# A change to a kernel

A Trainium2 kernel in Tile for eight cores. Each change is traced through the code before it is run; then its result is given, and at the end why.

## The inputs

From the reference program:

~~~python
kernel_name = 'mk_perceiver_d1_seqx_r8_75bda9'
~~~

The reference program's inputs, by name, type and shape, before any split over the cores:

~~~text
x: bfloat16 [16, 64, 128]
ctx_1024: bfloat16 [16, 1601, 128]
L0_xattn_ln1_g: bfloat16 [128]
L0_xattn_ln1_b: bfloat16 [128]
L0_xattn_ln2_g: bfloat16 [128]
L0_xattn_ln2_b: bfloat16 [128]
L0_xattn_Wq: bfloat16 [128, 1024]
L0_xattn_Wkv: bfloat16 [128, 2048]
L0_xattn_Wo: bfloat16 [1024, 128]
L0_attn_Wq: bfloat16 [256, 128]
L0_attn_Wk: bfloat16 [256, 128]
L0_attn_Wv: bfloat16 [256, 128]
L0_attn_Wo: bfloat16 [128, 256]
L0_attn_lq1: bfloat16 [16, 8]
L0_attn_lk1: bfloat16 [16, 8]
L0_attn_lq2: bfloat16 [16, 8]
L0_attn_lk2: bfloat16 [16, 8]
L0_attn_rms_scale: bfloat16 [16]
L0_ffn_gate_w: bfloat16 [8, 128]
L0_ffn_gate_b: bfloat16 [8]
L0_ffn_expert_w: bfloat16 [8, 128, 128]
L0_ffn_expert_b: bfloat16 [8, 128]
~~~

## The kernel

This version passes the check below. Parts that the changes do not touch are left out, as marked.

~~~python
from concourse import mybir
from concourse.kernels.custom_comms.mesh import tile_mesh_allgather_device
BF = mybir.dt.bfloat16
F32 = mybir.dt.float32
ACT = mybir.ActivationFunctionType
OP = mybir.AluOpType
AX = mybir.AxisListType
CORES = ("core_a", "core_b", "hbm")
D = 128
H = 16
DH = 64
NQ = 64
NKEY = 1601
NT = 13
EPS = 1e-5
def input_shard_spec():
    return {"x": (CORES, None, None), "ctx_1024": (CORES, None, None)}
class Kern:
    def __init__(self, tc, ins, outs, const, work, psum):
        self.tc, self.nc, self.ins, self.outs = tc, tc.nc, ins, outs
        self.const, self.work, self.psum = const, work, psum
    def ps(self, tag, dtype=F32):
        cols = 512 if dtype == F32 else 1024
        bufs = {"s": 3, "m": 2}.get(tag, 1)
        return self.psum.tile([128, cols], dtype, name="ps_" + tag, tag=tag, bufs=bufs)
    def load_first(self):
        nc, c, ins = self.nc, self.const, self.ins
        self.ones_f = c.tile([128, 128], BF, name="ones_f")
        nc.vector.memset(self.ones_f[:], 1.0)
        self.ident = c.tile([128, 128], BF, name="ident")
        nc.gpsimd.affine_select(
            self.ident[:], self.ones_f[:], pattern=[[1, 128]], base=0, channel_multiplier=-1,
            compare_op=OP.is_equal, fill=0.0,
        )
        self.xt = c.tile([128, D], BF, name="xt")
        self.col = c.tile([128, 4], BF, name="col")
        self.wkv = c.tile([128, 2048], BF, name="wkv")
        self.wq = c.tile([128, 1024], BF, name="wq")
        self.cx = [c.tile([128, 12, D], BF, name=f"cx{b}") for b in range(2)]
        self.gb = c.tile([128, 2, D], BF, name="gb")
        self.tl = c.tile([128, D], BF, name="tl")
        self.lo = [c.tile([128, D], BF, name=f"lo{b}") for b in range(2)]
        def colload(eng, i, k):
            eng.dma_start(out=self.col[:, i : i + 1], in_=ins["L0_xattn_" + k][:].unsqueeze(1))
        nc.sync.dma_start(out=self.xt[:], in_=ins["x"][:, :, :].rearrange("b q d -> (b q) d"))
        colload(nc.scalar, 0, "ln2_g")
        colload(nc.scalar, 1, "ln2_b")
        nc.sync.dma_start(out=self.wkv[:, 0:1024], in_=ins["L0_xattn_Wkv"][:, 0:1024])
        nc.sync.dma_start(out=self.wq[:], in_=ins["L0_xattn_Wq"][:, :])
        self.load_ctx(0, 0, 4)
        self.load_ctx(0, 4, 8)
        self.load_ctx(0, 8, 12)
        nc.scalar.preload_act_table_set("natural_log_exp_and_others")
        colload(nc.gpsimd, 2, "ln1_g")
        colload(nc.gpsimd, 3, "ln1_b")
        for i, k in enumerate(("ln1_g", "ln1_b")):
            nc.gpsimd.dma_start(
                out=self.gb[:, i, :],
                in_=ins["L0_xattn_" + k][:].unsqueeze(0).to_broadcast([128, D]),
            )
        self.colf = c.tile([128, 4], F32, name="colf")
        nc.gpsimd.tensor_scalar(self.colf[:, 0:1], self.col[:, 0:1], (1.0 + EPS) ** -0.5, None, OP.mult)
        nc.gpsimd.tensor_copy(self.colf[:, 1:2], self.col[:, 1:2])
        nc.gpsimd.tensor_copy(self.colf[:, 2:4], self.col[:, 2:4])
        ctx = ins["ctx_1024"]
        nc.sync.dma_start(out=self.tl[64:128, :], in_=ctx[0, 1536:1600, :])
        nc.sync.dma_start(out=self.tl[0:64, :], in_=ctx[1, 1536:1600, :])
        for b in range(2):
            nc.gpsimd.memset(self.lo[b][:], 0.0)
        for b in range(2):
            nc.sync.dma_start(
                out=self.lo[b][:].rearrange("(g r) d -> g r d", g=4)[:, 0, :],
                in_=ctx[b, 1600:1601, :].to_broadcast([4, D]),
            )
        for k in range(3):
            self.load_ctx(1, 4 * k, 4 * k + 4)
    def load_ctx(self, b, t0, t1):
        self.nc.sync.dma_start(
            out=self.cx[b][:, t0:t1, :],
            in_=self.ins["ctx_1024"][b, 0:1536, :].rearrange("(p t) d -> p t d", t=12)[:, t0:t1, :],
        )
    def load_rest(self):
        nc, c, ins = self.nc, self.const, self.ins
        nc.sync.dma_start(out=self.wkv[:, 1024:2048], in_=ins["L0_xattn_Wkv"][:, 1024:2048])
        self.wo = c.tile([128, 8, D], BF, name="wo")
        nc.sync.dma_start(out=self.wo[:], in_=ins["L0_xattn_Wo"][:, :].rearrange("(a p) c -> p a c", p=128))
        self.aw = c.tile([128, 3, 2, D], BF, name="aw")
        for i, k in enumerate(("Wq", "Wk", "Wv")):
            nc.sync.dma_start(
                out=self.aw[:, i], in_=ins["L0_attn_" + k][:, :].rearrange("(t p) c -> p t c", p=128)
            )
        self.awo = c.tile([128, 256], BF, name="awo")
        nc.sync.dma_start(out=self.awo[:], in_=ins["L0_attn_Wo"][:, :])
        self.lam = c.tile([128, 4, 128], BF, name="lam")
        for i, k in enumerate(("lq1", "lk1", "lq2", "lk2")):
            nc.sync.dma_start(
                out=self.lam[:, i, :],
                in_=ins["L0_attn_" + k][:, :].rearrange("h d -> (h d)").unsqueeze(0).to_broadcast([128, 128]),
            )
        self.rms = c.tile([128, 16], BF, name="rms")
        nc.sync.dma_start(
            out=self.rms[:], in_=ins["L0_attn_rms_scale"][:].unsqueeze(0).to_broadcast([128, 16])
        )
        self.ew = c.tile([128, 8, D], BF, name="ew")
        nc.sync.dma_start(out=self.ew[:], in_=ins["L0_ffn_expert_w"][:, :, :].rearrange("e d o -> d e o"))
        self.gw = c.tile([8, D], BF, name="gw")
        nc.sync.dma_start(out=self.gw[:], in_=ins["L0_ffn_gate_w"][:, :])
        self.eb = c.tile([8, D], BF, name="eb")
        nc.sync.dma_start(out=self.eb[:], in_=ins["L0_ffn_expert_b"][:, :])
        self.gbb = c.tile([128, 8], BF, name="gbb")
        nc.sync.dma_start(out=self.gbb[:], in_=ins["L0_ffn_gate_b"][:].unsqueeze(0).to_broadcast([128, 8]))
    def consts(self):
        nc, c = self.nc, self.const
        self.eps = c.tile([128, 2], F32, name="eps")
        nc.vector.memset(self.eps[:, 0:1], EPS)
        nc.vector.memset(self.eps[:, 1:2], EPS * EPS / (1.0 + EPS))
        warm = self.ps("a0")
        for i in range(26):
            nc.tensor.matmul(warm[:, 0:128], self.ones_f[:], self.ones_f[:], start=True, stop=True)
    def late_consts(self):
        nc, c = self.nc, self.const
        zer = c.tile([128, 512], BF, name="zer")
        nc.gpsimd.memset(zer[:], 0.0)
        self.neg = c.tile([128, 512], BF, name="neg")
        for b in range(2):
            sl = slice(64 * b, 64 * b + 64)
            nc.gpsimd.affine_select(
                self.neg[sl, :], zer[sl, :], pattern=[[0, 8], [1, 64]], base=0, channel_multiplier=-1,
                compare_op=OP.is_ge, fill=-1e30,
            )
        self.j2 = c.tile([128, 64], BF, name="j2")
        nc.gpsimd.tensor_copy(self.j2[0:64, :], self.ident[0:64, 0:64])
        nc.gpsimd.tensor_copy(self.j2[64:128, :], self.ident[64:128, 64:128])
        self.blk = c.tile([128, 128], BF, name="blk")
        sel1 = c.tile([128, 128], BF, name="sel1")
        sixt = c.tile([128, 128], BF, name="sixt")
# ... lines 137 to 145 left out
        prod = c.tile([128, 2, 128], F32, name="lamprod")
        nc.gpsimd.tensor_tensor(prod[:], self.lam[:, 0:4:2, :], self.lam[:, 1:4:2, :], OP.mult)
        dots = c.tile([128, 32], F32, name="lamdots")
        nc.vector.reduce_sum(dots[:], prod[:].rearrange("p a (h d) -> p (a h) d", d=8), axis=AX.X)
        le = c.tile([128, 32], F32, name="lame")
        nc.scalar.activation(le[:], dots[:], ACT.Exp)
        self.coef = c.tile([128, 16], F32, name="coef")
        nc.vector.memset(self.coef[0:64, :], 1.0)
        nc.vector.scalar_tensor_tensor(
            self.coef[64:128, :], le[64:128, 16:32], -0.8, le[64:128, 0:16], OP.add, OP.subtract
        )
    def head(self):
        nc, c, w = self.nc, self.const, self.work
        self.xl = [c.tile([128, NT, 130], BF, name=f"xl{b}") for b in range(2)]
        self.kT = [c.tile([128, NT, 128], BF, name=f"kT{b}") for b in range(2)]
        self.xlo = [c.tile([128, 4, 130], BF, name=f"xlo{b}") for b in range(2)]
        self.kTlo = [c.tile([128, 32], BF, name=f"kTlo{b}") for b in range(2)]
        self.Q = [c.tile([128, 16, 64], BF, name=f"Q{b}") for b in range(2)]
        self.lT = c.tile([128, 128], BF, name="lT")
        self.wkT = c.tile([128, 8, 128], BF, name="wkT")
        self.qT = [c.tile([128, 8, 64], BF, name=f"qT{b}") for b in range(2)]
        self.lch = {}
        st = w.tile([128, 6], F32, name="stl")
        nc.vector.bn_stats(st[:], self.xt[:])
        mv = w.tile([128, 2], F32, name="mvl")
        nc.vector.bn_aggr(mv[:], st[:])
        rs = w.tile([128, 1], F32, name="rsl")
        self.rstd(rs[:], mv[:, 1:2], 1)
        lh = w.tile([128, D], BF, name="lh")
        nc.vector.tensor_scalar(lh[:], self.xt[:], mv[:, 0:1], rs[:], OP.subtract, OP.mult)
        wf = self.wkT[:].rearrange("p a b -> p (a b)")
        pw = [self.ps("s", BF), self.ps("s", BF)]
        def wk_tr(hp):
            nc.tensor.transpose(
                pw[hp // 4][:, (hp % 4) * 128 : (hp % 4) * 128 + 128], self.wkv[:, hp * 128 : hp * 128 + 128],
                self.ident[:],
            )
        pl = self.ps("m", BF)
        nc.tensor.transpose(pl[:, 0:128], lh[:], self.ident[:])
        for hp in range(4):
# ... lines 186 to 190 left out
        for hp in range(4, 8):
            wk_tr(hp)
        nc.scalar.activation(wf[:, 512:1024], pw[1][:, 0:512], ACT.Copy, scale=0.125)
        pq = [self.ps("a0"), self.ps("a1")]
        for hp in range(8):
            nc.tensor.matmul(
                pq[hp // 4][:, (hp % 4) * 64 : (hp % 4) * 64 + 64], self.wq[:, hp * 128 : hp * 128 + 128],
                self.lT[:, 0:64], start=True, stop=True,
            )
        key = (0, 0)
        self.stats_of(key, self.chunk_src(0, 0))
        self.bn(key, 0)
        self.bn(key, 1)
        qf = self.qT[0][:].rearrange("p a b -> p (a b)")
        nc.vector.tensor_copy(qf[:, 0:256], pq[0][:, 0:256])
        nc.scalar.copy(qf[:, 256:512], pq[1][:, 0:256])
        self.bn(key, 2)
        self.bn(key, 3)
        self.aggr(key)
        ph = [self.ps("a2"), self.ps("s")]
        for hp in range(8):
            for i in range(2):
                self.absorb(ph[i][:, 64 * hp : 64 * hp + 64], 0, i, hp)
        self.rstd_of(key)
        self.norm_of(key, 0, 1)
        nc.scalar.copy(self.Q[0][:, 0:8, :].rearrange("p h q -> p (h q)"), ph[0][:])
        nc.vector.tensor_copy(self.Q[0][:, 8:16, :].rearrange("p h q -> p (h q)"), ph[1][:])
        xh = self.lch[key, "x"]
        p0 = self.ps("m", BF)
        nc.tensor.transpose(p0[:, 0:128], xh[:, 0, :], self.ident[:])
        nc.scalar.activation(
            self.kT[0][:, 0, :], p0[:, 0:128], ACT.Identity, bias=self.colf[:, 3:4], scale=self.colf[:, 2:3]
        )
        pq1 = self.ps("a0")
        for hp in range(8):
            nc.tensor.matmul(
                pq1[:, hp * 64 : hp * 64 + 64], self.wq[:, hp * 128 : hp * 128 + 128],
                self.lT[:, 64:128], start=True, stop=True,
            )
        self.norm_of(key, 1, 4)
        p1 = self.ps("m", BF)
        for i in range(1, 4):
            nc.tensor.transpose(p1[:, i * 128 : i * 128 + 128], xh[:, i, :], self.ident[:])
        self.kcol(self.kT[0][:, 1:4, :].rearrange("p a b -> p (a b)"), p1[:, 128:512])
        self.affine(self.xl[0][:, 0:4, 0:128], xh[:], 4, nc.vector)
        nc.vector.tensor_copy(self.qT[1][:].rearrange("p a b -> p (a b)"), pq1[:])
    def absorb(self, out, b, i, hp):
        sl = slice(64 * i, 64 * i + 64)
        self.nc.tensor.matmul(out, self.wkT[sl, hp, :], self.qT[b][sl, hp, :], start=True, stop=True)
    def queries_b1(self, i):
        pm = self.ps("m")
        for hp in range(8):
            self.absorb(pm[:, 64 * hp : 64 * hp + 64], 1, i, hp)
        self.nc.vector.tensor_copy(
            self.Q[1][:, 8 * i : 8 * i + 8, :].rearrange("p h q -> p (h q)"), pm[:]
        )
    def keys_fill(self):
        nc = self.nc
        for b in range(2):
            nc.gpsimd.memset(self.xl[b][:, :, 128:129], 1.0)
            nc.gpsimd.memset(self.xlo[b][:], 0.0)
            for g in range(4):
                nc.gpsimd.memset(self.xlo[b][32 * g : 32 * g + 1, g, 128:129], 1.0)
    def stats_of(self, key, srcs):
        w = self.work
        mv = w.tile([128, 4, 2], F32, name="mv", bufs=4)
        st = w.tile([128, 4, 6], F32, name="st4", bufs=3)
        rs = w.tile([128, 4], F32, name="rs", bufs=4)
        self.lch[key] = [srcs, mv, rs, st]
        return len(srcs)
    def bn(self, key, i):
        srcs, mv, rs, st = self.lch[key]
        self.nc.vector.bn_stats(st[:, i, :], srcs[i])
    def aggr(self, key):
        srcs, mv, rs, st = self.lch[key]
        n = len(srcs)
        for i in range(n):
            self.nc.vector.bn_aggr(mv[:, i, :], st[:, i, :])
    def rstd_of(self, key):
        srcs, mv, rs, st = self.lch[key]
        self.rstd(rs[:, 0 : len(srcs)], mv[:, 0 : len(srcs), 1])
    def rstd(self, out, var, e=0):
        nc = self.nc
        lnv = self.work.tile([128, 4], F32, name="lnv", bufs=3)
        n = out.shape[-1]
        nc.scalar.activation(lnv[:, 0:n], var, ACT.Ln, bias=self.eps[:, e : e + 1])
        nc.scalar.activation(out, lnv[:, 0:n], ACT.Exp, scale=-0.5)
    def all_stats(self, key, srcs):
        for i in range(self.stats_of(key, srcs)):
            self.bn(key, i)
        self.aggr(key)
    def norm_of(self, key, i0=0, i1=None):
        nc, w = self.nc, self.work
        srcs, mv, rs, st = self.lch[key]
        if i0 == 0:
            self.lch[key, "x"] = w.tile([128, 4, D], BF, name="xh", bufs=4)
        xh = self.lch[key, "x"]
        for i in range(i0, len(srcs) if i1 is None else i1):
            nc.vector.tensor_scalar(xh[:, i, :], srcs[i], mv[:, i, 0:1], rs[:, i : i + 1], OP.subtract, OP.mult)
    def chunk_src(self, b, t0):
        return [self.cx[b][:, t, :] for t in range(t0, t0 + 4)]
    def kcol(self, out, in_):
        self.nc.vector.tensor_scalar(out, in_, self.colf[:, 2:3], self.colf[:, 3:4], OP.mult, OP.add)
    def affine(self, dst, xh, n, eng):
        w = self.work
        xg = w.tile([128, 4, D], BF, name="xg", bufs=3)
        g = self.gb[:, 0, :].unsqueeze(1).to_broadcast([128, n, D])
        bb = self.gb[:, 1, :].unsqueeze(1).to_broadcast([128, n, D])
        eng.tensor_tensor(xg[:, 0:n, :], xh, g, OP.mult)
        eng.tensor_tensor(dst, xg[:, 0:n, :], bb, OP.add)
    def chunk_A(self, b, t0, eng):
        self.affine(self.xl[b][:, t0 : t0 + 4, 0:128], self.lch[(b, t0), "x"][:], 4, eng)
    def chunk_T(self, b, t0):
        xh = self.lch[(b, t0), "x"]
        pt = self.lch[(b, t0), "p"] = self.ps("m", BF)
        for i in range(4):
            self.nc.tensor.transpose(pt[:, i * 128 : i * 128 + 128], xh[:, i, :], self.ident[:])
    def chunk_E(self, b, t0):
        self.kcol(self.kT[b][:, t0 : t0 + 4, :].rearrange("p a b -> p (a b)"), self.lch[(b, t0), "p"][:, 0:512])
    def tail_A(self):
        nc, w = self.nc, self.work
        xh = self.lch["tail", "x"]
        xg = w.tile([128, 4, D], BF, name="xt3")
        self.affine(xg[:, 0:3, :], xh[:, 0:3, :], 3, nc.gpsimd)
        for b in range(2):
            ts = slice(64 - 64 * b, 128 - 64 * b)
            nc.gpsimd.tensor_copy(self.xl[b][ts, 12, 0:128], xg[ts, 0, :])
            for g in range(4):
                nc.gpsimd.tensor_copy(
                    self.xlo[b][32 * g : 32 * g + 1, g, 0:128], xg[32 * g : 32 * g + 1, 1 + b, :]
                )
            ls = slice(64 * b, 64 * b + 64)
            nc.gpsimd.tensor_copy(self.kT[b][:, 12, ls], self.lT[:, ls])
    def tail_T(self):
        nc = self.nc
        xh = self.lch["tail", "x"]
        pt = self.lch["tail", "p"] = self.ps("m", BF)
        for i in range(3):
            nc.tensor.transpose(pt[:, i * 128 : i * 128 + 128], xh[:, i, :], self.ident[:])
        nc.tensor.transpose(pt[:, 384:512], self.lT[:], self.ident[:])
    def tail_E(self):
        nc = self.nc
        pt = self.lch["tail", "p"]
        for b in range(2):
            tc_ = 64 - 64 * b
            ls = slice(64 * b, 64 * b + 64)
            self.kcol(self.kT[b][:, 12, tc_ : tc_ + 64], pt[:, tc_ : tc_ + 64])
            self.kcol(self.kTlo[b][:], pt[:, 128 + 128 * b : 129 + 128 * b].to_broadcast([128, 32]))
            nc.vector.tensor_copy(self.xl[b][ls, 12, 0:128], pt[ls, 384:512])
    def scores(self, b, t, h):
        nc = self.nc
        Qf = self.Q[b][:].rearrange("p h q -> p (h q)")
        ps = self.ps("s")
        if t == "lo":
            for g in range(4):
                nc.tensor.matmul(
                    ps[32 * g : 32 * g + 32, 0:256], self.kTlo[b][:], Qf[:, 256 * g : 256 * g + 256],
                    start=True, stop=True, tile_position=(0, 32 * g),
                )
            p = self.work.tile([128, 256], BF, name="plo", bufs=2)
            nc.scalar.activation(p[:], ps[:, 0:256], ACT.Exp)
            return p
        nc.tensor.matmul(ps[:], self.kT[b][:, t, :], Qf[:, 512 * h : 512 * h + 512], start=True, stop=True)
        p = self.work.tile([128, 512], BF, name="pT", bufs=10)
        nc.scalar.activation(p[:], ps[:], ACT.Exp)
        return p
    def pv(self, b, t, p, h, first, last):
        nc = self.nc
        if first and h == 0:
            self.acc = [self.ps(f"a{k}") for k in range(3)]
        for j in range(4 * h, 4 * h + 4):
            if t == "lo":
                lhsT, rhs = p[0][:, 128 * (j % 2) : 128 * (j % 2) + 128], self.xlo[b][:, j // 2, 0:129]
            else:
                lhsT, rhs = p[h][:, 128 * (j % 4) : 128 * (j % 4) + 128], self.xl[b][:, t, 0:129]
            nc.tensor.matmul(
                self.acc[j // 3][:, (j % 3) * 129 : (j % 3) * 129 + 129], lhsT, rhs,
                start=(first and j % 3 == 0), stop=last, skip_group_check=True,
            )
    def drain_acc(self, b):
        nc, w = self.nc, self.work
        a = self.a = w.tile([128, 8, D], BF, name="aN", bufs=2)
        n = (3, 3, 2)
        v = [self.acc[k][:, 0 : n[k] * 129].rearrange("p (j e) -> p j e", e=129) for k in range(3)]
        r = w.tile([128, 8], F32, name="rA", bufs=2)
        def recip(k):
            nc.vector.reciprocal(r[:, 3 * k : 3 * k + n[k]], v[k][:, :, 128])
        def mul(k):
            nc.vector.tensor_tensor(
                a[:, 3 * k : 3 * k + n[k], :], v[k][:, :, 0:128],
                r[:, 3 * k : 3 * k + n[k]].unsqueeze(2).to_broadcast([128, n[k], 128]), OP.mult,
            )
        if b == 0:
            for k in range(3):
                recip(k)
                mul(k)
        else:
            recip(0)
            recip(1)
            mul(0)
            recip(2)
            mul(2)
            for j in range(3):
                nc.scalar.activation(a[:, 3 + j, :], v[1][:, j, 0:128], ACT.Copy, scale=r[:, 3 + j : 4 + j])
    def out_proj_T(self, b, h):
        nc, w = self.nc, self.work
        if h == 0:
            self.aT = w.tile([128, 1024], BF, name="aT", bufs=2)
        pt = self.ps("m", BF)
        for j in range(4):
            nc.tensor.transpose(pt[:, j * 128 : j * 128 + 128], self.a[:, 4 * h + j, :], self.ident[:])
        dst = self.aT[:, 512 * h : 512 * h + 512]
        if b == 1 and h == 1:
            nc.scalar.copy(dst, pt[:, 0:512])
        else:
            nc.vector.tensor_copy(dst, pt[:, 0:512])
    def out_proj(self, b):
        nc = self.nc
        po = self.ps("m")
        ob = po[64 * b : 64 * b + 64, 0:128]
        for h in range(16):
            nc.tensor.matmul(
                ob, self.aT[:, 64 * h : 64 * h + 64], self.M[:, h, :], start=(h == 0), stop=(h == 15)
            )
        sl = slice(64 * b, 64 * b + 64)
        nc.vector.tensor_tensor(self.x1[sl, :], ob, self.xt[sl, :], OP.add)
    def cross_attention(self):
        nc = self.nc
        steps = [(0, t) for t in range(NT)] + [(0, "lo")]
        steps += [(1, t) for t in range(4)] + [(1, "lo")] + [(1, t) for t in range(4, NT)]
        n0 = 14
        first = {0, n0}
        last = {n0 - 1, len(steps) - 1}
        def S(b, t0):
            return lambda: self.all_stats((b, t0), self.chunk_src(b, t0))
        def N(b, t0, eng=None):
            def f():
                self.norm_of((b, t0))
                if eng is not None:
                    self.chunk_A(b, t0, eng)
            return f
        def T(b, t0):
            return lambda: self.chunk_T(b, t0)
        def E(b, t0):
            return lambda: self.chunk_E(b, t0)
        g = nc.gpsimd
        def R(b, t0):
            return lambda: self.rstd_of((b, t0))
        def tail_S():
            self.all_stats("tail", [self.tl[:], self.lo[0][:], self.lo[1][:]])
        def tail_N():
            self.rstd_of("tail")
            self.norm_of("tail")
            self.tail_A()
        def A(b, t0, eng):
            return lambda: self.chunk_A(b, t0, eng)
        extra = {
            0: [S(0, 4), R(0, 4)],
            1: [N(0, 4), T(0, 4)],
            2: [S(0, 8), E(0, 4), A(0, 4, nc.vector)],
            3: [R(0, 8), tail_S],
            4: [N(0, 8, g)],
            5: [T(0, 8), tail_N],
            6: [E(0, 8), S(1, 0)],
            7: [self.tail_T, R(1, 0)],
            8: [self.tail_E, lambda: self.queries_b1(0)],
            9: [N(1, 0, g), S(1, 4)],
            10: [T(1, 0), R(1, 4), lambda: self.queries_b1(1)],
            11: [E(1, 0), N(1, 4, g)],
            12: [T(1, 4), S(1, 8)],
            13: [E(1, 4), R(1, 8)],
            14: [N(1, 8, g)],
            15: [self.fold_v_T],
            16: [self.fold_v_E],
            17: [T(1, 8), lambda: self.out_proj_T(0, 0)],
            18: [E(1, 8), lambda: self.out_proj_T(0, 1)],
            19: [lambda: self.fold_m(0)],
            20: [lambda: self.fold_m(1)],
            21: [lambda: self.fold_m(2)],
            22: [lambda: self.fold_m(3)],
            23: [self.late_consts, lambda: self.out_proj(0)],
            24: [self.tail_weights_a],
            25: [self.tail_weights_b],
            26: [self.tail_weights_c],
        }
        lag = 2
        P = {}
        for i in range(len(steps) + lag):
            k = i - lag
            for h in range(2):
                if i < len(steps) and not (steps[i][1] == "lo" and h == 1):
                    P.setdefault(i, []).append(self.scores(*steps[i], h))
                if k >= 0:
                    b, t = steps[k]
                    self.pv(b, t, P[k], h, k in first, k in last)
            if k in last:
                self.drain_acc(steps[k][0])
            for f in extra.get(i, ()):
                f()
        self.masks()
        self.out_proj_T(1, 0)
        self.out_proj_T(1, 1)
        self.out_proj(1)
    def fold_v_T(self):
        nc, c, w = self.nc, self.const, self.work
        self.fv = self.ps("m", BF)
        for hp in range(8):
            nc.tensor.transpose(
                self.fv[:, hp * 128 : hp * 128 + 128], self.wkv[:, 1024 + hp * 128 : 1152 + hp * 128], self.ident[:]
            )
        self.wvT = w.tile([128, 8, 128], BF, name="wvT")
        self.M = c.tile([128, 16, D], BF, name="M")
    def fold_v_E(self):
        self.nc.vector.tensor_copy(self.wvT[:].rearrange("p a b -> p (a b)"), self.fv[:])
    def fold_m(self, n):
        nc = self.nc
        i, k = n // 2, n % 2
        sl = slice(64 * i, 64 * i + 64)
        pm = self.ps("m")
        for a in range(4):
            hp = 4 * k + a
            nc.tensor.matmul(
                pm[:, a * 128 : a * 128 + 128], self.wvT[sl, hp, :], self.wo[sl, hp, :], start=True, stop=True
            )
        nc.vector.tensor_copy(
            self.M[:, 8 * i + 4 * k : 8 * i + 4 * k + 4, :].rearrange("p a b -> p (a b)"), pm[:]
        )
    def tail_weights_a(self):
        nc, c, w = self.nc, self.const, self.work
        pt = self.ps("m", BF)
        for i in range(3):
            for t in range(2):
                nc.tensor.transpose(
                    pt[:, (2 * i + t) * 128 : (2 * i + t) * 128 + 128], self.aw[:, i, t, :], self.ident[:]
                )
        self.wqm = c.tile([128, 2, 4, 128], BF, name="wqm")
        nc.gpsimd.memset(self.wqm[:], 0.0)
        src = pt[:, 0:256].rearrange("p (t g m e) -> p t g m e", t=2, g=4, m=4)
        dst = self.wqm[:].rearrange("p t m (g n e) -> p t m g n e", g=4, n=4)
        for t in range(2):
            for m in range(4):
                nc.vector.tensor_copy(dst[:, t, m, :, m, :], src[:, t, :, m, :])
        self.wkvT = c.tile([128, 512], BF, name="wkvT")
        nc.vector.tensor_copy(self.wkvT[:], pt[:, 256:768])
    def tail_weights_b(self):
        nc, c, w = self.nc, self.const, self.work
        wos = w.tile([128, 16, 16], BF, name="wos")
# ... lines 538 to 546 left out
        self.woT = c.tile([128, 264], BF, name="woT")
        nc.vector.tensor_copy(self.woT[:], pw[:, 0:264])
        self.vx = c.tile([128, 16, 17], BF, name="vx")
        nc.gpsimd.memset(self.vx[:, :, 16:17], 1.0)
    def tail_weights_c(self):
# ... lines 552 to 554 left out
        self.gsum = c.tile([128, 8], F32, name="gsum")
        nc.vector.tensor_scalar(self.gsum[:], pg[:, 0:8], -1.0, None, OP.mult)
        self.ewc = c.tile([128, 1024], BF, name="ewc")
        ewf = self.ew[:].rearrange("p e o -> p (e o)")
        for h in range(2):
# ... lines 560 to 564 left out
            )
    def masks(self):
        self.Sb = [self.ps(f"a{k}") for k in range(3)] + [self.ps("s")]
        for g in range(4):
            self.nc.tensor.matmul(
                self.Sb[g][:], self.ident[:], self.neg[:], start=True, stop=False, skip_group_check=True
            )
    def ln_stats(self, src, name):
        nc, w = self.nc, self.work
        st = w.tile([128, 6], F32, name="st" + name)
        nc.vector.bn_stats(st[:], src)
        mv = w.tile([128, 2], F32, name="mv" + name)
        nc.vector.bn_aggr(mv[:], st[:])
        rs = w.tile([128, 1], F32, name="rs" + name)
        self.rstd(rs[:], mv[:, 1:2])
        return mv, rs
    def self_attn(self):
        nc, w = self.nc, self.work
        mv, rs = self.ln_stats(self.x1[:], "a")
        xn = w.tile([128, D], BF, name="xna")
        nc.vector.tensor_scalar(xn[:], self.x1[:], mv[:, 0:1], rs[:], OP.subtract, OP.mult)
        pt = self.ps("m", BF)
        nc.tensor.transpose(pt[:, 0:128], xn[:], self.ident[:])
        XT = w.tile([128, D], BF, name="xTa")
# ... lines 589 to 599 left out
        kT = w.tile([128, 2, 128], BF, name="kTa")
        qT = [w.tile([128, 4, 128], BF, name=f"qTa{t}") for t in range(2)]
# ... lines 602 to 615 left out
        P = w.tile([128, 4, 8, 64], BF, name="Pa")
        sc = 1.0 / (8.0 ** 0.5)
        O = [self.ps("m"), self.ps("m")]
# ... lines 619 to 630 left out
        On = w.tile([128, 2, 16, 16], BF, name="On")
        R = w.tile([128, 2, 16], F32, name="Ra")
# ... lines 633 to 642 left out
        pt = self.ps("s")
        for b in range(2):
            for c2 in range(2):
                nc.tensor.matmul(
                    pt[:, c2 * 128 + b * 64 : c2 * 128 + b * 64 + 64],
                    On[:, b, 8 * c2 : 8 * c2 + 8, :].rearrange("p h e -> p (h e)"), self.j2[:],
                    start=True, stop=True,
                )
        sq = w.tile([128, 256], BF, name="sq")
        nc.scalar.activation(sq[:], pt[:, 0:256], ACT.Square)
        oT = w.tile([128, 256], BF, name="oT")
        nc.vector.tensor_copy(oT[:], pt[:, 0:256])
        pm = self.ps("s")
        nc.tensor.matmul(pm[:, 0:256], self.blk[:], sq[:], start=True, stop=True)
        ln = w.tile([128, 256], F32, name="lnr")
        nc.scalar.activation(ln[:], pm[:, 0:256], ACT.Ln, bias=self.eps[:, 0:1])
        rr = w.tile([128, 256], BF, name="rr")
        nc.scalar.activation(rr[:], ln[:], ACT.Exp, scale=-0.5)
        oN = w.tile([128, 256], BF, name="oN")
        nc.vector.tensor_tensor(oN[:], oT[:], rr[:], OP.mult)
        px = self.ps("m")
        for t in range(2):
            nc.tensor.matmul(
                px[:, 0:128], oN[:, t * 128 : t * 128 + 128], self.woT[:, t * 128 : t * 128 + 128],
                start=(t == 0), stop=(t == 1),
            )
        self.x2b = w.tile([128, D], BF, name="x2b")
        nc.vector.tensor_tensor(self.x2b[:], self.x1[:], px[:, 0:128], OP.add)
        nc.vector.tensor_tensor(self.x2[:], self.x1[:], px[:, 0:128], OP.add)
        self.x2l = w.tile([128, D], BF, name="x2l")
        nc.vector.tensor_tensor(self.x2l[:], self.x2[:], self.x2b[:], OP.subtract)
    def ffn(self):
        nc, w = self.nc, self.work
        pt = [self.ps("m", BF), self.ps("m", BF)]
        xT = [w.tile([128, D], BF, name=f"xTf{i}") for i in range(2)]
        for i, src in enumerate((self.x2b, self.x2l)):
            nc.tensor.transpose(pt[i][:, 0:128], src[:], self.ident[:])
            nc.scalar.copy(xT[i][:], pt[i][:, 0:128])
        mv, rs = self.ln_stats(self.x2[:], "f")
        pg = self.ps("s")
        Y = [self.ps("a0"), self.ps("a1")]
        nc.tensor.matmul(pg[:, 0:8], xT[0][:], self.woT[:, 256:264], start=True, stop=False)
        nc.tensor.matmul(pg[:, 0:8], xT[1][:], self.woT[:, 256:264], start=False, stop=True)
        for h in range(2):
            nc.tensor.matmul(Y[h][:], xT[0][:], self.ewc[:, 512 * h : 512 * h + 512], start=True, stop=True)
        mr = w.tile([128, 1], F32, name="mrf")
        nc.vector.tensor_tensor(mr[:], mv[:, 0:1], rs[:], OP.mult)
        gb = w.tile([128, 8], F32, name="gbf")
        nc.vector.scalar_tensor_tensor(gb[:], self.gsum[:], mr[:], self.gbb[:], OP.mult, OP.add)
        lg = w.tile([128, 8], F32, name="lg")
        nc.vector.scalar_tensor_tensor(lg[:], pg[:, 0:8], rs[:], gb[:], OP.mult, OP.add)
        m8 = w.tile([128, 8], F32, name="m8")
        nc.vector.max(m8[:], lg[:])
        nm = w.tile([128, 1], F32, name="nm")
        nc.vector.tensor_scalar(nm[:], m8[:, 0:1], -1.0, None, OP.mult)
        e = w.tile([128, 8], F32, name="e8")
        nc.scalar.activation(e[:], lg[:], ACT.Exp, bias=nm[:])
        ek = w.tile([128, 8], F32, name="ek")
        sm = w.tile([128, 1], F32, name="sm")
        nc.vector.scalar_tensor_tensor(ek[:], lg[:], m8[:, 1:2], e[:], OP.is_ge, OP.mult, accum_out=sm[:])
        gt = w.tile([128, 8], F32, name="gt")
        nc.vector.tensor_scalar(gt[:], ek[:], rs[:], None, OP.mult)
        ekb = w.tile([128, 8], BF, name="ekb")
        nc.vector.tensor_copy(ekb[:], ek[:])
        Yg = [w.tile([128, 4, D], BF, name=f"Yg{h}") for h in range(2)]
        nc.vector.tensor_tensor(
            Yg[0][:], Y[0][:].rearrange("p (e o) -> p e o", e=4),
            gt[:, 0:4].unsqueeze(2).to_broadcast([128, 4, D]), OP.mult,
        )
        for i in range(4):
            nc.scalar.activation(Yg[1][:, i, :], Y[1][:, i * 128 : i * 128 + 128], ACT.Copy, scale=gt[:, 4 + i : 5 + i])
        pe = self.ps("m", BF)
        nc.tensor.transpose(pe[0:8, 0:128], ekb[:], self.ident[:])
        ekT = w.tile([8, 128], BF, name="ekT")
        nc.vector.tensor_copy(ekT[:], pe[0:8, 0:128])
        rg = w.tile([128, 1], F32, name="rg")
        nc.vector.reciprocal(rg[:], sm[:])
        acc = self.ps("a2")
        for n, (h, i) in enumerate([(1, 0), (1, 1), (0, 0), (0, 1), (0, 2), (0, 3), (1, 2), (1, 3)]):
            nc.tensor.matmul(acc[:, 0:128], self.ident[:], Yg[h][:, i, :], start=(n == 0), stop=False)
        nc.tensor.matmul(acc[:, 0:128], ekT[:], self.eb[:], start=False, stop=True)
        yo = w.tile([128, D], BF, name="yo")
        nc.vector.scalar_tensor_tensor(yo[:], acc[:, 0:128], rg[:], self.x2[:], OP.mult, OP.add)
        return yo
def kernel(tc, ins, outs):
    nc = tc.nc
# ... lines 729 to 732 left out
    ):
        k = Kern(tc, ins, outs, const, work, psum)
        k.x1 = const.tile([128, D], F32, name="x1")
        k.x2 = const.tile([128, D], F32, name="x2")
        ET = mybir.EngineType
        with tc.manual_schedule(engines={ET.PE, ET.Activation, ET.DVE, ET.Pool, ET.SP}):
            k.load_first()
            k.consts()
            k.head()
            k.keys_fill()
            k.load_rest()
            k.cross_attention()
            k.self_attn()
            y = k.ffn()
        every = const.tile([128, 8, D], BF, name="every")
# ... lines 748 to 752 left out
~~~

## The check

Each version is built for the chip and then run in the instruction-level simulator with its race detector on. The run must end, and the outputs must be finite and agree with the reference within bounds. A version can fail by a data race, a semaphore race, a deadlock, NaN or inf, wrong values, a read of memory that it has not written, or a refusal by the build. The simulator fills memory that was never written with NaN and refuses most reads of bytes that still belong to an earlier tile. Tile gives a tile its slot at its first write; tiles of one tag take their slots in the order in which the code first writes them, while other ready work may be reordered; a deadlock over slots is found when the kernel is built. The race detector takes semaphore waits and drains, with what follows from them, as order. Queue order serves between TensorE's matmuls and transposes, except in the row-tile case below; on another engine it does not order a compute instruction's write after an earlier compute instruction's read, whatever the distance. It also counts as data races, when nothing orders them, two engines on one PSUM bank and 32-partition quadrant, reads included; two matmuls from different row tiles of one tiling mode into one bank and quadrant; and two Pool instructions in which different Q7 cores both read or both write the same 16 partitions, the cores being counted from each operand's start partition. A wait on an engine's compute instruction covers its earlier compute instructions. Most reads of SBUF or PSUM bytes last written under another tensor's name are refused, padding included.

## Change 1, to the kernel above

~~~diff
--- before.py
+++ after.py
@@ -158,13 +158,14 @@
         nc, c, w = self.nc, self.const, self.work
         self.xl = [c.tile([128, NT, 130], BF, name=f"xl{b}") for b in range(2)]
         self.kT = [c.tile([128, NT, 128], BF, name=f"kT{b}") for b in range(2)]
-        self.xlo = [c.tile([128, 4, 130], BF, name=f"xlo{b}") for b in range(2)]
+        self.xlo = [c.tile([128, 130], BF, name=f"xlo{b}") for b in range(2)]
         self.kTlo = [c.tile([128, 32], BF, name=f"kTlo{b}") for b in range(2)]
         self.Q = [c.tile([128, 16, 64], BF, name=f"Q{b}") for b in range(2)]
         self.lT = c.tile([128, 128], BF, name="lT")
         self.wkT = c.tile([128, 8, 128], BF, name="wkT")
         self.qT = [c.tile([128, 8, 64], BF, name=f"qT{b}") for b in range(2)]
         self.lch = {}
+        self.aT = c.tile([128, 16, 2, 64], BF, name="aT")
         st = w.tile([128, 6], F32, name="stl")
         nc.vector.bn_stats(st[:], self.xt[:])
         mv = w.tile([128, 2], F32, name="mvl")
@@ -201,17 +202,22 @@
         self.stats_of(key, self.chunk_src(0, 0))
         self.bn(key, 0)
         self.bn(key, 1)
+        self.aggr(key, 0, 2)
+        self.rstd_pool(key, 0, 2)
         qf = self.qT[0][:].rearrange("p a b -> p (a b)")
         nc.vector.tensor_copy(qf[:, 0:256], pq[0][:, 0:256])
         nc.scalar.copy(qf[:, 256:512], pq[1][:, 0:256])
         self.bn(key, 2)
         self.bn(key, 3)
-        self.aggr(key)
+        self.aggr(key, 2, 4)
+        self.rstd_pool(key, 2, 4)
         ph = [self.ps("a2"), self.ps("s")]
         for hp in range(8):
             for i in range(2):
                 self.absorb(ph[i][:, 64 * hp : 64 * hp + 64], 0, i, hp)
-        self.rstd_of(key)
+        warm = self.ps("s")
+        for i in range(12):
+            nc.tensor.matmul(warm[:, 0:128], self.ident[:], self.ones_f[:], start=True, stop=True)
         self.norm_of(key, 0, 1)
         nc.scalar.copy(self.Q[0][:, 0:8, :].rearrange("p h q -> p (h q)"), ph[0][:])
         nc.vector.tensor_copy(self.Q[0][:, 8:16, :].rearrange("p h q -> p (h q)"), ph[1][:])
@@ -221,10 +227,10 @@
         nc.scalar.activation(
             self.kT[0][:, 0, :], p0[:, 0:128], ACT.Identity, bias=self.colf[:, 3:4], scale=self.colf[:, 2:3]
         )
-        pq1 = self.ps("a0")
+        self.pq1 = self.ps("a0")
         for hp in range(8):
             nc.tensor.matmul(
-                pq1[:, hp * 64 : hp * 64 + 64], self.wq[:, hp * 128 : hp * 128 + 128],
+                self.pq1[:, hp * 64 : hp * 64 + 64], self.wq[:, hp * 128 : hp * 128 + 128],
                 self.lT[:, 64:128], start=True, stop=True,
             )
         self.norm_of(key, 1, 4)
@@ -232,25 +238,27 @@
         for i in range(1, 4):
             nc.tensor.transpose(p1[:, i * 128 : i * 128 + 128], xh[:, i, :], self.ident[:])
         self.kcol(self.kT[0][:, 1:4, :].rearrange("p a b -> p (a b)"), p1[:, 128:512])
-        self.affine(self.xl[0][:, 0:4, 0:128], xh[:], 4, nc.vector)
-        nc.vector.tensor_copy(self.qT[1][:].rearrange("p a b -> p (a b)"), pq1[:])
+        nc.vector.tensor_copy(self.qT[1][:].rearrange("p a b -> p (a b)"), self.pq1[:])
+        self.keys_fill()
+        self.affine(self.xl[0][:, 0:2, 0:128], xh[:, 0:2, :], 2, nc.gpsimd)
+        self.affine(self.xl[0][:, 2:4, 0:128], xh[:, 2:4, :], 2, nc.gpsimd)
     def absorb(self, out, b, i, hp):
         sl = slice(64 * i, 64 * i + 64)
         self.nc.tensor.matmul(out, self.wkT[sl, hp, :], self.qT[b][sl, hp, :], start=True, stop=True)
-    def queries_b1(self, i):
-        pm = self.ps("m")
+    def queries_b1(self):
+        pm = [self.ps("m"), self.ps("m")]
         for hp in range(8):
-            self.absorb(pm[:, 64 * hp : 64 * hp + 64], 1, i, hp)
-        self.nc.vector.tensor_copy(
-            self.Q[1][:, 8 * i : 8 * i + 8, :].rearrange("p h q -> p (h q)"), pm[:]
-        )
+            for i in range(2):
+                self.absorb(pm[i][:, 64 * hp : 64 * hp + 64], 1, i, hp)
+        for i in range(2):
+            self.nc.vector.tensor_copy(
+                self.Q[1][:, 8 * i : 8 * i + 8, :].rearrange("p h q -> p (h q)"), pm[i][:]
+            )
     def keys_fill(self):
         nc = self.nc
         for b in range(2):
             nc.gpsimd.memset(self.xl[b][:, :, 128:129], 1.0)
-            nc.gpsimd.memset(self.xlo[b][:], 0.0)
-            for g in range(4):
-                nc.gpsimd.memset(self.xlo[b][32 * g : 32 * g + 1, g, 128:129], 1.0)
+            nc.gpsimd.memset(self.xlo[b][:, 128:129], 1.0)
     def stats_of(self, key, srcs):
         w = self.work
         mv = w.tile([128, 4, 2], F32, name="mv", bufs=4)
@@ -261,11 +269,13 @@
     def bn(self, key, i):
         srcs, mv, rs, st = self.lch[key]
         self.nc.vector.bn_stats(st[:, i, :], srcs[i])
-    def aggr(self, key):
+    def aggr(self, key, i0=0, i1=None):
         srcs, mv, rs, st = self.lch[key]
-        n = len(srcs)
-        for i in range(n):
+        for i in range(i0, len(srcs) if i1 is None else i1):
             self.nc.vector.bn_aggr(mv[:, i, :], st[:, i, :])
+    def rstd_pool(self, key, i0, i1):
+        srcs, mv, rs, st = self.lch[key]
+        self.nc.gpsimd.tensor_scalar(rs[:, i0:i1], mv[:, i0:i1, 1], EPS, -0.5, OP.add, OP.pow)
     def rstd_of(self, key):
         srcs, mv, rs, st = self.lch[key]
         self.rstd(rs[:, 0 : len(srcs)], mv[:, 0 : len(srcs), 1])
@@ -311,15 +321,14 @@
         nc, w = self.nc, self.work
         xh = self.lch["tail", "x"]
         xg = w.tile([128, 4, D], BF, name="xt3")
-        self.affine(xg[:, 0:3, :], xh[:, 0:3, :], 3, nc.gpsimd)
+        nc.gpsimd.tensor_tensor(
+            xg[:, 0:3, :], xh[:, 0:3, :], self.gb[:, 0, :].unsqueeze(1).to_broadcast([128, 3, D]), OP.mult
+        )
         for b in range(2):
             ts = slice(64 - 64 * b, 128 - 64 * b)
-            nc.gpsimd.tensor_copy(self.xl[b][ts, 12, 0:128], xg[ts, 0, :])
-            for g in range(4):
-                nc.gpsimd.tensor_copy(
-                    self.xlo[b][32 * g : 32 * g + 1, g, 0:128], xg[32 * g : 32 * g + 1, 1 + b, :]
-                )
             ls = slice(64 * b, 64 * b + 64)
+            nc.gpsimd.tensor_tensor(self.xl[b][ts, 12, 0:128], xg[ts, 0, :], self.gb[ts, 1, :], OP.add)
+            nc.gpsimd.tensor_tensor(self.xlo[b][:, 0:128], xg[:, 1 + b, :], self.gb[:, 1, :], OP.add)
             nc.gpsimd.tensor_copy(self.kT[b][:, 12, ls], self.lT[:, ls])
     def tail_T(self):
         nc = self.nc
@@ -358,13 +367,21 @@
         nc = self.nc
         if first and h == 0:
             self.acc = [self.ps(f"a{k}") for k in range(3)]
+        if t == "lo":
+            if h == 0:
+                for j in (0, 4, 6, 1, 5, 7, 2, 3):
+                    g = j // 2
+                    nc.tensor.matmul(
+                        self.acc[j // 3][:, (j % 3) * 129 : (j % 3) * 129 + 129],
+                        p[0][32 * g : 32 * g + 1, 128 * (j % 2) : 128 * (j % 2) + 128],
+                        self.xlo[b][32 * g : 32 * g + 1, 0:129],
+                        start=False, stop=last, skip_group_check=True, tile_position=(32 * g, 0),
+                    )
+            return
         for j in range(4 * h, 4 * h + 4):
-            if t == "lo":
-                lhsT, rhs = p[0][:, 128 * (j % 2) : 128 * (j % 2) + 128], self.xlo[b][:, j // 2, 0:129]
-            else:
-                lhsT, rhs = p[h][:, 128 * (j % 4) : 128 * (j % 4) + 128], self.xl[b][:, t, 0:129]
             nc.tensor.matmul(
-                self.acc[j // 3][:, (j % 3) * 129 : (j % 3) * 129 + 129], lhsT, rhs,
+                self.acc[j // 3][:, (j % 3) * 129 : (j % 3) * 129 + 129],
+                p[h][:, 128 * (j % 4) : 128 * (j % 4) + 128], self.xl[b][:, t, 0:129],
                 start=(first and j % 3 == 0), stop=last, skip_group_check=True,
             )
     def drain_acc(self, b):
@@ -393,30 +410,28 @@
             for j in range(3):
                 nc.scalar.activation(a[:, 3 + j, :], v[1][:, j, 0:128], ACT.Copy, scale=r[:, 3 + j : 4 + j])
     def out_proj_T(self, b, h):
-        nc, w = self.nc, self.work
-        if h == 0:
-            self.aT = w.tile([128, 1024], BF, name="aT", bufs=2)
+        nc = self.nc
         pt = self.ps("m", BF)
         for j in range(4):
             nc.tensor.transpose(pt[:, j * 128 : j * 128 + 128], self.a[:, 4 * h + j, :], self.ident[:])
-        dst = self.aT[:, 512 * h : 512 * h + 512]
+        dst = self.aT[:, 8 * h : 8 * h + 8, b, :]
+        src = pt[:, 0:512].rearrange("p (h q) -> p h q", h=8)
         if b == 1 and h == 1:
-            nc.scalar.copy(dst, pt[:, 0:512])
+            nc.scalar.copy(dst, src)
         else:
-            nc.vector.tensor_copy(dst, pt[:, 0:512])
-    def out_proj(self, b):
+            nc.vector.tensor_copy(dst, src)
+    def out_proj(self):
         nc = self.nc
         po = self.ps("m")
-        ob = po[64 * b : 64 * b + 64, 0:128]
         for h in range(16):
             nc.tensor.matmul(
-                ob, self.aT[:, 64 * h : 64 * h + 64], self.M[:, h, :], start=(h == 0), stop=(h == 15)
-            )
-        sl = slice(64 * b, 64 * b + 64)
-        nc.vector.tensor_tensor(self.x1[sl, :], ob, self.xt[sl, :], OP.add)
+                po[:, 0:128], self.aT[:, h].rearrange("p b q -> p (b q)"), self.M[:, h, :],
+                start=(h == 0), stop=(h == 15),
+            )
+        nc.vector.tensor_tensor(self.x1[:], po[:, 0:128], self.xt[:], OP.add)
     def cross_attention(self):
         nc = self.nc
-        steps = [(0, t) for t in range(NT)] + [(0, "lo")]
+        steps = [(0, t) for t in range(NT - 1)] + [(0, "lo"), (0, NT - 1)]
         steps += [(1, t) for t in range(4)] + [(1, "lo")] + [(1, t) for t in range(4, NT)]
         n0 = 14
         first = {0, n0}
@@ -445,17 +460,17 @@
         def A(b, t0, eng):
             return lambda: self.chunk_A(b, t0, eng)
         extra = {
-            0: [S(0, 4), R(0, 4)],
-            1: [N(0, 4), T(0, 4)],
-            2: [S(0, 8), E(0, 4), A(0, 4, nc.vector)],
+            0: [S(0, 4)],
+            1: [R(0, 4), N(0, 4, g)],
+            2: [T(0, 4), S(0, 8), E(0, 4)],
             3: [R(0, 8), tail_S],
             4: [N(0, 8, g)],
             5: [T(0, 8), tail_N],
             6: [E(0, 8), S(1, 0)],
             7: [self.tail_T, R(1, 0)],
-            8: [self.tail_E, lambda: self.queries_b1(0)],
-            9: [N(1, 0, g), S(1, 4)],
-            10: [T(1, 0), R(1, 4), lambda: self.queries_b1(1)],
+            8: [self.tail_E, N(1, 0, g)],
+            9: [self.queries_b1, S(1, 4)],
+            10: [T(1, 0), R(1, 4)],
             11: [E(1, 0), N(1, 4, g)],
             12: [T(1, 4), S(1, 8)],
             13: [E(1, 4), R(1, 8)],
@@ -465,13 +480,11 @@
             17: [T(1, 8), lambda: self.out_proj_T(0, 0)],
             18: [E(1, 8), lambda: self.out_proj_T(0, 1)],
             19: [lambda: self.fold_m(0)],
-            20: [lambda: self.fold_m(1)],
-            21: [lambda: self.fold_m(2)],
-            22: [lambda: self.fold_m(3)],
-            23: [self.late_consts, lambda: self.out_proj(0)],
-            24: [self.tail_weights_a],
-            25: [self.tail_weights_b],
-            26: [self.tail_weights_c],
+            21: [lambda: self.fold_m(1)],
+            22: [self.late_consts],
+            23: [self.tail_weights_a],
+            24: [self.tail_weights_b],
+            25: [self.tail_weights_c],
         }
         lag = 2
         P = {}
@@ -487,10 +500,10 @@
                 self.drain_acc(steps[k][0])
             for f in extra.get(i, ()):
                 f()
-        self.masks()
         self.out_proj_T(1, 0)
         self.out_proj_T(1, 1)
-        self.out_proj(1)
+        self.out_proj()
+        self.masks()
     def fold_v_T(self):
         nc, c, w = self.nc, self.const, self.work
         self.fv = self.ps("m", BF)
@@ -502,19 +515,21 @@
         self.M = c.tile([128, 16, D], BF, name="M")
     def fold_v_E(self):
         self.nc.vector.tensor_copy(self.wvT[:].rearrange("p a b -> p (a b)"), self.fv[:])
-    def fold_m(self, n):
-        nc = self.nc
-        i, k = n // 2, n % 2
-        sl = slice(64 * i, 64 * i + 64)
-        pm = self.ps("m")
+    def fold_m(self, k):
+        nc = self.nc
+        pm = [self.ps("m"), self.ps("m")]
         for a in range(4):
             hp = 4 * k + a
-            nc.tensor.matmul(
-                pm[:, a * 128 : a * 128 + 128], self.wvT[sl, hp, :], self.wo[sl, hp, :], start=True, stop=True
-            )
-        nc.vector.tensor_copy(
-            self.M[:, 8 * i + 4 * k : 8 * i + 4 * k + 4, :].rearrange("p a b -> p (a b)"), pm[:]
-        )
+            for i in range(2):
+                sl = slice(64 * i, 64 * i + 64)
+                nc.tensor.matmul(
+                    pm[i][:, a * 128 : a * 128 + 128], self.wvT[sl, hp, :], self.wo[sl, hp, :],
+                    start=True, stop=True,
+                )
+        for i in range(2):
+            nc.vector.tensor_copy(
+                self.M[:, 8 * i + 4 * k : 8 * i + 4 * k + 4, :].rearrange("p a b -> p (a b)"), pm[i][:]
+            )
     def tail_weights_a(self):
         nc, c, w = self.nc, self.const, self.work
         pt = self.ps("m", BF)
@@ -650,8 +665,6 @@
                 )
         sq = w.tile([128, 256], BF, name="sq")
         nc.scalar.activation(sq[:], pt[:, 0:256], ACT.Square)
-        oT = w.tile([128, 256], BF, name="oT")
-        nc.vector.tensor_copy(oT[:], pt[:, 0:256])
         pm = self.ps("s")
         nc.tensor.matmul(pm[:, 0:256], self.blk[:], sq[:], start=True, stop=True)
         ln = w.tile([128, 256], F32, name="lnr")
@@ -659,7 +672,7 @@
         rr = w.tile([128, 256], BF, name="rr")
         nc.scalar.activation(rr[:], ln[:], ACT.Exp, scale=-0.5)
         oN = w.tile([128, 256], BF, name="oN")
-        nc.vector.tensor_tensor(oN[:], oT[:], rr[:], OP.mult)
+        nc.vector.tensor_tensor(oN[:], pt[:, 0:256], rr[:], OP.mult)
         px = self.ps("m")
         for t in range(2):
             nc.tensor.matmul(
@@ -680,11 +693,13 @@
             nc.scalar.copy(xT[i][:], pt[i][:, 0:128])
         mv, rs = self.ln_stats(self.x2[:], "f")
         pg = self.ps("s")
-        Y = [self.ps("a0"), self.ps("a1")]
+        Y = [self.ps("a0"), self.ps("a1"), self.ps("a2")]
+        ne = (3, 3, 2)
         nc.tensor.matmul(pg[:, 0:8], xT[0][:], self.woT[:, 256:264], start=True, stop=False)
         nc.tensor.matmul(pg[:, 0:8], xT[1][:], self.woT[:, 256:264], start=False, stop=True)
-        for h in range(2):
-            nc.tensor.matmul(Y[h][:], xT[0][:], self.ewc[:, 512 * h : 512 * h + 512], start=True, stop=True)
+        for h in range(3):
+            n = ne[h] * 128
+            nc.tensor.matmul(Y[h][:, 0:n], xT[0][:], self.ewc[:, 384 * h : 384 * h + n], start=True, stop=True)
         mr = w.tile([128, 1], F32, name="mrf")
         nc.vector.tensor_tensor(mr[:], mv[:, 0:1], rs[:], OP.mult)
         gb = w.tile([128, 8], F32, name="gbf")
@@ -704,21 +719,25 @@
         nc.vector.tensor_scalar(gt[:], ek[:], rs[:], None, OP.mult)
         ekb = w.tile([128, 8], BF, name="ekb")
         nc.vector.tensor_copy(ekb[:], ek[:])
-        Yg = [w.tile([128, 4, D], BF, name=f"Yg{h}") for h in range(2)]
-        nc.vector.tensor_tensor(
-            Yg[0][:], Y[0][:].rearrange("p (e o) -> p e o", e=4),
-            gt[:, 0:4].unsqueeze(2).to_broadcast([128, 4, D]), OP.mult,
-        )
-        for i in range(4):
-            nc.scalar.activation(Yg[1][:, i, :], Y[1][:, i * 128 : i * 128 + 128], ACT.Copy, scale=gt[:, 4 + i : 5 + i])
+        Yg = [w.tile([128, 3, D], BF, name=f"Yg{h}") for h in range(3)]
+        for h in (0, 2):
+            n = ne[h]
+            nc.vector.tensor_tensor(
+                Yg[h][:, 0:n, :], Y[h][:, 0 : n * 128].rearrange("p (e o) -> p e o", e=n),
+                gt[:, 3 * h : 3 * h + n].unsqueeze(2).to_broadcast([128, n, D]), OP.mult,
+            )
+        for i in range(3):
+            nc.scalar.activation(
+                Yg[1][:, i, :], Y[1][:, i * 128 : i * 128 + 128], ACT.Copy, scale=gt[:, 3 + i : 4 + i]
+            )
         pe = self.ps("m", BF)
         nc.tensor.transpose(pe[0:8, 0:128], ekb[:], self.ident[:])
         ekT = w.tile([8, 128], BF, name="ekT")
         nc.vector.tensor_copy(ekT[:], pe[0:8, 0:128])
         rg = w.tile([128, 1], F32, name="rg")
         nc.vector.reciprocal(rg[:], sm[:])
-        acc = self.ps("a2")
-        for n, (h, i) in enumerate([(1, 0), (1, 1), (0, 0), (0, 1), (0, 2), (0, 3), (1, 2), (1, 3)]):
+        acc = self.ps("s")
+        for n, (h, i) in enumerate([(1, 0), (0, 0), (0, 1), (0, 2), (1, 1), (1, 2), (2, 0), (2, 1)]):
             nc.tensor.matmul(acc[:, 0:128], self.ident[:], Yg[h][:, i, :], start=(n == 0), stop=False)
         nc.tensor.matmul(acc[:, 0:128], ekT[:], self.eb[:], start=False, stop=True)
         yo = w.tile([128, D], BF, name="yo")
@@ -739,7 +758,6 @@
             k.load_first()
             k.consts()
             k.head()
-            k.keys_fill()
             k.load_rest()
             k.cross_attention()
             k.self_attn()
~~~

### Trace

1. The hunks in order.
 - `head`: `xlo` shrinks to [128,130]. `aT` becomes a const tile [128,16,2,64].
 - `head`: `aggr` is split in two, `rstd_pool` on Pool replaces `rstd_of`, and 12 warm matmuls go to a new "s" tile.
 - `head`: `pq1` becomes an attribute, and the first `affine` moves to Pool after `keys_fill`.
 - `queries_b1` and `fold_m`: two "m" tiles each, row halves interleaved.
 - `tail_A`: the bias add is written straight into `xl` and `xlo`.
 - `pv`: the "lo" case becomes eight K=1 matmuls at `tile_position=(32 * g, 0)`.
 - `out_proj_T`/`out_proj`: one joint projection of both batches. Steps and `extra` are reordered, and `masks` moves after `out_proj`.
 - `self_attn`: `oT` is dropped.
 - `ffn`: Y over three banks, acc in "s".

2. Head slots. Tag "s" has 3 slots: `pw[0]`, `pw[1]`, `ph[1]`, then `warm` as the fourth tile. It needs the `pw[0]` slot, whose copies to `wf` belong to the earlier evacuation (partly in unprinted lines 186 to 190). `warm` is never read, and the later "s" user of its slot waits for it only on PE. No cycle is seen among the printed lines.

3. `rstd_pool`. `mv[:, 0:2, 1]` is written by two `bn_aggr` calls before the first call, and `mv[:, 2:4, 1]` before the second. Pool reads SBUF only and writes `rs[:, 0:2]` and `rs[:, 2:4]`. (var+EPS)^-0.5 is the same quantity as the Ln/Exp pair. `norm_of(key, 0, 1)` reads `rs[:, 0:1]`, and Tile tracks that dependence. Values agree.

4. `affine` on Pool. xh[:,0:2], gb broadcast and `xg[:, 0:2, :]` all start at partition 0, so cores match. `keys_fill` writes column 128 of `xl`, while the affine writes 0:128. Each `xlo` byte in 0:129 is written: 128 here, 0:128 in `tail_A`.

5. `queries_b1`, for hp=0: i=0 uses rows 0:64 into `pm[0]`, i=1 uses rows 64:128 into `pm[1]`. Do two row tiles share a bank? "m" has two bank-sized slots, so each row tile has its own. The same holds in `fold_m`, whose `pm[i]` is indexed by the row half. Both copies follow in code order, so the two slots are freed.

6. Step order. Batch 0 is now t=0..11, "lo" at index 12, t=12 at index 13. `first={0,14}` still sets start on index 0 and 14, and the last index 13 stops. "lo" is at 12 and 18, neither first, so `start=False` finds bits already set on all accumulated columns. Scores of "lo" at i=12 need `kTlo` (`tail_E`, i=8), and pv at i=14 needs `xlo` (`tail_A`, i=5). Both precede.

7. Operands of the new "lo" matmul. p[0][32g:32g+1, 128*(j%2)…] is the row of group g holding columns 256g + 128(j%2), that is query block j=2g+(j%2). `xlo[b][32g:32g+1, 0:129]` is the last key's row: `lo` is loaded at row 0 of each 32-group. Both start at partition 32g, matching the row tile. The old version summed 128 rows with zeros, so the value is equal.

8. Banks of those eight matmuls. The code is `for j in (0, 4, 6, 1, 5, 7, 2, 3): g = j // 2` writing `self.acc[j // 3]`.
 - First trips: j=0 g=0 bank a0; j=4 g=2 bank a1; j=6 g=3 bank a2.
 - Middle: j=1 g=0 a0; j=5 g=2 a1; j=7 g=3 a2.
 - Last: j=2 g=1 a0; j=3 g=1 a1.
 Does any bank get two row tiles? Yes. a0 receives row tile 0 (j=0, 1) and then row tile 32 (j=2). a1 receives row tile 64 (j=4, 5) and then row tile 32 (j=3). Only a2 stays with one.

9. Do those writes meet in a quadrant? lhsT has 128 columns, so each output covers partitions 0 to 127, all four quadrants. The column ranges differ (j=2 at 258:387, j=1 at 129:258), but the Trainium skill's PSUM page says a collision goes by bank and quadrant, not address, and that two TensorE writes from different row tiles of one tiling mode into one bank and quadrant raise it. All eight share one mode, 32 rows by 128 columns.

10. Does anything order j=1 before j=2? Between them stand only j=5 and j=7, matmuls in other banks. They depend on the same p and `xlo`, already available, so no wait is called for. Tile gives two TensorE instructions queue order only. The Trainium skill's TensorE page says matmuls in distinct row groups run concurrently, starting about 4 ns apart, so two intervening matmuls do not let 129 columns finish. The order of j spaces the pairs without closing the gap. The same pair recurs for b=1 at pv of index 18.

11. `tail_A`, briefly. For b=0, `gb[64:128, 1, :]` is read from start partition 64, so partitions 64 to 79 belong to core 0. The next add reads `gb[:, 1, :]` from partition 0, where they belong to core 4. These are two Pool reads of the same partitions by different cores. The `xlo` add depends on the earlier multiply into `xg`. This is a second candidate of the same class. For b=1 the start is 0, and cores agree.

12. `aT`: four (b,h) blocks fill `[:, 8h:8h+8, b, :]`, all before the single `out_proj`. `aT[:, h]` flattens to 128 contiguous columns, and the output row 64b+q matches `xt`. `fold_m(0)` and `fold_m(1)` fill all 16 heads of M by i=21.

13. Tail: `oN` takes one PSUM input, `pt`, with `rr` in SBUF, which is legal. Y splits 3+3+2 experts at columns 0, 384, 768, and gt slices 0:3, 3:6, 6:8 agree. The acc order names all eight pairs once.

14. Weighing. Values, slots and written bytes hold where printed. The row-tile writes into a0 and a1 in step 10 are unordered on every schedule. The forecast is a data race, with the PSUM bank conflict in the "lo" branch as the firm ground.

Verdict before the run: it fails with a data race (chance of passing: 6 in 100).

### Result

The version was refused by the build.

~~~text
AssertionError: tensor_scalar on nc.gpsimd: op0=add and op1=pow must each be one of bypass, add, subtract, mult, max, min, is_equal, is_gt, is_ge, is_le, is_lt, the Pool engine's TENSOR_SCALAR op set (neuron-cc: NCC_IXCG966 "Instruction engine check failed (Pool)"; a bit-vector op pair is a Vector-engine-only form there, NCC_IBIR766). not_equal and the bit-vector ops run on nc.vector.tensor_scalar; divide, pow, mod and abs_max on neither engine's tensor_scalar
~~~

## Trying a fix

The message refuses a `tensor_scalar` on `nc.gpsimd` with op0=add and op1=pow; pow is outside the Pool engine's set, and the message adds that it runs on neither engine's `tensor_scalar`. The one such line is in `rstd_pool`, added by the change and called in `head` for columns 0:2 and 2:4. Step 3 checked its values, not whether the operation exists. Moving it to `nc.vector` would therefore fail too. A repair has to supply (var + EPS)^-0.5 for the same column range at the same two places, so that the split statistics stay. The existing `rstd` does this with a ScalarE `ACT.Ln`, biased by `self.eps[:, 0:1]`, and an `ACT.Exp` scaled by -0.5. The other printed `nc.gpsimd.tensor_scalar`, in `load_first`, uses mult on tensors and evaluates its power in Python.

~~~diff
--- before.py
+++ after.py
@@ -276,5 +276,5 @@
     def rstd_pool(self, key, i0, i1):
         srcs, mv, rs, st = self.lch[key]
-        self.nc.gpsimd.tensor_scalar(rs[:, i0:i1], mv[:, i0:i1, 1], EPS, -0.5, OP.add, OP.pow)
+        self.rstd(rs[:, i0:i1], mv[:, i0:i1, 1])
     def rstd_of(self, key):
         srcs, mv, rs, st = self.lch[key]
~~~

The build no longer meets pow. Each call handles two columns, so `lnv[:, 0:2]` fits, and its three slots are freed by the Exp reads. ScalarE waits only for `bn_aggr`, so no cycle arises. The refusal hid the fault of step 10: row tiles 0 and 64 meet row tile 32 in banks a0 and a1. A data race is therefore the likely next message. Chance of passing: 10 in 100.

The patched version failed with a data race.

~~~text
concourse.bass_interp.WorkerRaceCondition: Worker process crashed during simulation: 1 (exit code 1), 2 (exit code 1), 3 (exit code 1), 4 (exit code 1), 5 (exit code 1), 6 (exit code 1), 7 (exit code 1), 8 (exit code 1)
Worker 1 raised bass_rust.PsumBankConflict: PSUM bank conflict (core 0): PE WRITE(ps_a0_378) and the earlier PE WRITE(ps_a0_378) both use PSUM bank 0, partitions 0-31, and nothing orders them: the earlier instruction is PE instruction #500 and engine PE is only synchronized with PE instructions through #446. PSUM collision: two Tensor Engine matmuls from different row tiles (stationary operands at SBUF partitions 0 and 32, tiling mode 32x128) write the same PSUM bank quadrant (partitions 0-127 and 0-127) without ordering. The PE array runs different row tiles of one tiling mode concurrently; o [cut]
[cut]
~~~

### A second try, on top of the first

The first fault is gone; a race it hid now shows. The message, cut at its end, names two PE writes of `ps_a0_378` from row tiles 0 and 32 in mode 32x128. In the "lo" branch of `pv`, the row tile is j // 2 and the bank j // 3, so j=0, 1 and j=2 meet in a0, as steps 8 to 10 found; j=4, 5 and j=3 meet in a1. The repair chosen here is one row tile per bank for these "lo" matmuls. Three score groups, 384 columns each from 0, 384 and 640, allow g = j // 3 and keep the K=1 matmuls. Step 11's candidate may need a cure too: after the b=0 add reads `gb` from partition 64, the `xlo` add reads it from 0. A full add into `xg[:, 0, :]`, then copies, makes the cores agree.

~~~diff
--- before.py
+++ after.py
@@ -325,8 +325,9 @@
             xg[:, 0:3, :], xh[:, 0:3, :], self.gb[:, 0, :].unsqueeze(1).to_broadcast([128, 3, D]), OP.mult
         )
+        nc.gpsimd.tensor_tensor(xg[:, 0, :], xg[:, 0, :], self.gb[:, 1, :], OP.add)
         for b in range(2):
             ts = slice(64 - 64 * b, 128 - 64 * b)
             ls = slice(64 * b, 64 * b + 64)
-            nc.gpsimd.tensor_tensor(self.xl[b][ts, 12, 0:128], xg[ts, 0, :], self.gb[ts, 1, :], OP.add)
+            nc.gpsimd.tensor_copy(self.xl[b][ts, 12, 0:128], xg[ts, 0, :])
             nc.gpsimd.tensor_tensor(self.xlo[b][:, 0:128], xg[:, 1 + b, :], self.gb[:, 1, :], OP.add)
             nc.gpsimd.tensor_copy(self.kT[b][:, 12, ls], self.lT[:, ls])
@@ -352,11 +353,11 @@
         ps = self.ps("s")
         if t == "lo":
-            for g in range(4):
+            for g, q in enumerate((0, 384, 640)):
                 nc.tensor.matmul(
-                    ps[32 * g : 32 * g + 32, 0:256], self.kTlo[b][:], Qf[:, 256 * g : 256 * g + 256],
+                    ps[32 * g : 32 * g + 32, 0:384], self.kTlo[b][:], Qf[:, q : q + 384],
                     start=True, stop=True, tile_position=(0, 32 * g),
                 )
-            p = self.work.tile([128, 256], BF, name="plo", bufs=2)
-            nc.scalar.activation(p[:], ps[:, 0:256], ACT.Exp)
+            p = self.work.tile([128, 384], BF, name="plo", bufs=2)
+            nc.scalar.activation(p[0:96, :], ps[0:96, 0:384], ACT.Exp)
             return p
         nc.tensor.matmul(ps[:], self.kT[b][:, t, :], Qf[:, 512 * h : 512 * h + 512], start=True, stop=True)
@@ -370,9 +371,10 @@
         if t == "lo":
             if h == 0:
-                for j in (0, 4, 6, 1, 5, 7, 2, 3):
-                    g = j // 2
+                for j in (0, 3, 6, 1, 4, 7, 2, 5):
+                    g = j // 3
+                    q = 128 * j - min(384 * g, 640)
                     nc.tensor.matmul(
                         self.acc[j // 3][:, (j % 3) * 129 : (j % 3) * 129 + 129],
-                        p[0][32 * g : 32 * g + 1, 128 * (j % 2) : 128 * (j % 2) + 128],
+                        p[0][32 * g : 32 * g + 1, q : q + 128],
                         self.xlo[b][32 * g : 32 * g + 1, 0:129],
                         start=False, stop=last, skip_group_check=True, tile_position=(32 * g, 0),
~~~

Banks a0, a1 and a2 now receive only row tiles 0, 32 and 64. Offsets for j=6 and 7 become 128 and 256, inside the group that starts at 640. Exp reads partitions 0 to 95, all written, and `plo` grows by 256 bytes per buffer, more than offset by the smaller `xlo`. All Pool reads of `gb` start at partition 0. What remains is a third fault among the many reordered slots, or in the left-out lines. Chance of passing: 72 in 100.

The patched version passed the check.

The check passes with the power on ScalarE and one row tile per `acc` bank, which cures both faults that the messages named; the patched version was not run on a chip. It gives up the Pool half of the `rstd_pool` idea and keeps the split statistics. The hunk in `tail_A` answers no printed message: that the `gb` reads need "a cure too" was not shown, and no run tested that hunk alone. That it "makes the cores agree" holds for `gb` only: for b=0 the copy reads `xg[ts, 0, :]` from partition 64, and the next add reads `xg[:, 1 + b, :]` from partition 0.

## Why change 1 failed

The deciding rule comes from the build's message: each op slot of a Pool `tensor_scalar` must hold an op of a fixed set, and pow has no place in either engine's form. Before the change these columns took the power through `ACT.Ln` and `ACT.Exp` on ScalarE, so no op list was in question.

The first run with that mended brought out the second fault, whose rule is the one that steps 9 and 10 apply: two matmuls from different row tiles of one tiling mode must not write one PSUM bank and quadrant unordered, and TensorE queue order does not serve across row tiles. Before the change, the "lo" matmuls used all 128 rows of the array, so queue order was enough.

On a chip. The build refuses this version, so no program exists and nothing reaches a chip.

The trace in hindsight. Step 3 went wrong. It ended "Values agree" after checking memory, slices and mathematics, and never asked whether `OP.pow` is an op that Pool's `tensor_scalar` takes. The printed code gave reason to ask: the only other Pool `tensor_scalar` shown, in `load_first`, uses `OP.mult`, and the old `rstd` used Ln and Exp on ScalarE. Knowing the build's op set settles it from that one line.

Steps 8 to 10 hold. The run after the first patch reported their conflict in a0. The patched version takes both the row tile and the bank from j // 3, so a1, where row tiles 64 and 32 met, is mended as well.

Step 11 calls its pair of `gb` reads a second candidate. No printed part of a message named them, and the patched version changed them along with the banks.

Step 14 ranked a run-time fault without first clearing the build.

To carry over. When a change moves arithmetic to another engine, check each op of each new instruction against the op set of that engine and that instruction form before looking for races; here `pow` was refused in Pool's `tensor_scalar`, and the race found by the trace showed only once the build went through.
